# A change to a kernel

A Trainium2 kernel in Tile. Each change is traced through the code before it is run; then its result is given, and at the end why.

## The inputs

From the reference program:

~~~python
kernel_name = 'mk_adj_resnorm_d2_adj_512_050c91'
_drawn_inputs = setup_inputs
def setup_inputs(seed: int = 0):
    np.random.seed(seed)
    _w = jnp.asarray
    def _rec_inputs():
        import jax
        import jax.numpy as jnp
        _gk = jax.random.key(seed)
        x = -0.0002928 + 1 * jax.random.normal(jax.random.fold_in(_gk, 1), (3327, 512), jnp.float32)
        _a = jax.random.bernoulli(jax.random.fold_in(_gk, 2), 0.00961827, (3327, 3327))
        _af = _a.astype(jnp.float32)
        adj = _af
        return x, adj
    x, adj = _rec_inputs()
    def _L0_gnn_setup():
        import jax, jax.numpy as jnp
        import numpy as np
        N = 8192
        D = 512
        L = 2
        NEG_SLOPE = 0.01
        def _gat_layer(x, W, adj):
            proj = x @ W
            Wh, Ws = jnp.split(proj, 2, axis=-1)
            scores = Wh @ Ws.T
            a = jax.nn.softmax(scores, axis=-1) * adj
            out = a @ Wh
            out = out + x
            return jax.nn.leaky_relu(out, NEG_SLOPE)
        key = jax.random.key(seed)
        k1, k2, k3 = jax.random.split(key, 3)
        inputs = jax.random.normal(k1, (N, D), dtype=jnp.float32)
        adj = jax.random.randint(k2, (N, N), 0, 2).astype(jnp.float32)
        W_stack = jax.random.normal(k3, (L, D, 2 * D), dtype=jnp.float32) * (1.0 / np.sqrt(D))
        return {'inputs': inputs, 'adj': adj, 'W_stack': W_stack}
    _L0_gnn_all = _L0_gnn_setup()
    _L0_gnn_in = {k: v for k, v in _L0_gnn_all.items() if k in ('W_stack', )}
    del _L0_gnn_all
    def _L1_gnn_setup():
        import jax, jax.numpy as jnp
        import numpy as np
        def _bin_sign(v):
            return jnp.sign(v)
        def _bin_sign_z(v):
            return jnp.maximum(jnp.sign(v), 0.0)
        key = jax.random.key(seed)
        k1, k2, k3 = jax.random.split(key, 3)
        N, D_IN, D_OUT = (8192, 512, 512)
        x = jax.random.normal(k1, (N, D_IN), dtype=jnp.float32)
        support = jax.random.uniform(k2, (N, N), dtype=jnp.float32)
        weight = jax.random.normal(k3, (D_OUT, D_IN), dtype=jnp.float32)
        return {'x': x, 'support': support, 'weight': weight}
    _L1_gnn_all = _L1_gnn_setup()
    _L1_gnn_in = {k: v for k, v in _L1_gnn_all.items() if k in ('weight', )}
    del _L1_gnn_all
    return {
        "x": x,
        "adj": adj,
        "L0_gnn_W_stack": _L0_gnn_in["W_stack"],
        "L1_gnn_weight": _L1_gnn_in["weight"],
    }
def setup_inputs(seed=0):
    import zlib
    import numpy as np
    out = dict(_drawn_inputs(seed))
    spreads = {}
    factors = {}
    for name, (base, spread) in spreads.items():
        noise = np.random.default_rng([zlib.crc32(name.encode()), seed]).standard_normal(out[name].shape)
        drawn = base * np.exp(spread * noise) if base else spread * noise
        out[name] = jnp.asarray(drawn.astype(out[name].dtype))
    for name, factor in factors.items():
        out[name] = (out[name] * factor).astype(out[name].dtype)
    return out
~~~

## The kernel

This version passes the check below. Parts that the changes do not touch are left out, as marked.

~~~python
from contextlib import ExitStack
import concourse.bass as bass
import concourse.tile as tile
from concourse import mybir
from concourse.bass import ts
from concourse.masks import make_identity
from concourse._compat import with_exitstack
F32 = mybir.dt.float32
F16 = mybir.dt.float16
F8 = mybir.dt.float8e4
BF16 = mybir.dt.bfloat16
I32 = mybir.dt.int32
AF = mybir.ActivationFunctionType
ALU = mybir.AluOpType
AX = mybir.AxisListType
PSUM = bass.MemoryType.PSUM
P = 128
CT = 4
CW = CT * P
B = 32
HW = CW // 2
NEG_SLOPE = 0.01
EPS = 1e-5
FAR = -1e30
# ... lines 25 to 33 left out
):
    nc = tc.nc
    N, D = x.shape
    L = w_stack.shape[0]
    KD = D // P
    HD = D // 2
    NT = -(-N // P)
    NC = -(-NT // CT)
    NQ = NT // 2
    assert NT % 2 == 0 and D == 4 * P
    def rows(t):
        return min(P, N - t * P)
    def tiles_of(c):
        return range(c * CT, min(NT, (c + 1) * CT))
    def halves_of(c):
        return [g for g in (2 * c, 2 * c + 1) if g < NQ]
    def half_tiles(g):
        return (2 * g, 2 * g + 1)
    def half_cols(g):
        return g * HW, min(HW, N - g * HW)
    keep = ctx.enter_context(tc.tile_pool(name="keep", bufs=1))
    ring = ctx.enter_context(tc.tile_pool(name="ring", bufs=2))
    ops = ctx.enter_context(tc.tile_pool(name="ops", bufs=2))
    small = ctx.enter_context(tc.tile_pool(name="small", bufs=4))
    ps_ch = ctx.enter_context(tc.tile_pool(name="ps_ch", bufs=3, space=PSUM))
    ps_acc = ctx.enter_context(tc.tile_pool(name="ps_acc", bufs=4, space=PSUM))
    ps_tr = ctx.enter_context(tc.tile_pool(name="ps_tr", bufs=1, space=PSUM))
    LOOK = 2 * NQ + 4
    SBUFS = LOOK + 3
    def slot(shape, dtype, name):
        return ring.tile(shape, dtype, tag="s", bufs=SBUFS, name=name)
    ident = keep.tile([P, P], F32, name="ident")
    make_identity(nc, ident)
    ident_h = keep.tile([P, P], BF16, name="ident_h")
    nc.vector.tensor_copy(ident_h, ident)
    eps = keep.tile([P, 1], F32, name="eps")
    nc.vector.memset(eps, EPS)
    mv = keep.tile([P, NT, 2], F32, name="mv")
    nc.vector.memset(mv, 1.0)
    rstd = keep.tile([P, NT], F32, name="rstd")
    cnt = keep.tile([P, NQ * NQ], F16, name="cnt")
    nc.vector.memset(cnt, 0.0)
    pad = P - rows(NT - 1)
    there = keep.tile([P, 2], F32, name="there")
    nc.vector.reduce_sum(there[:, 0:1], ident[:, : P - pad], axis=AX.X)
    nc.vector.tensor_scalar(there[:, 1:2], there[:, 0:1], -1.0, -FAR, ALU.add, ALU.mult)
    wh = [keep.tile([P, 3, HD], F32, name=f"wh{q}") for q in range(NQ)]
# ... lines 81 to 89 left out
    def load_rows(eng, dst, src, r):
        cut = r - r % 16
        engines = eng if isinstance(eng, tuple) else (eng,)
        if cut:
            engines[0].dma_start(out=dst[:cut], in_=src[:cut])
        if cut < r:
            engines[-1].dma_start(out=dst[cut:r], in_=src[cut:r])
    def load_laid(eng, dst, src, n):
        full = n // B
        cut = (n - full * B) // 16 * 16
        for a in range(P // B):
            if full:
                eng.dma_start(
                    out=dst[ts(a, B), :full],
                    in_=src[: full * B, ts(a, P)].rearrange("(r v) f -> v r f", v=B),
                )
            for lo, hi in ((0, cut), (cut, n - full * B)):
                if lo < hi:
                    eng.dma_start(
                        out=dst[a * B + lo : a * B + hi, full],
                        in_=src[full * B + lo : full * B + hi, ts(a, P)],
                    )
    def w_rows_of(l, h, k):
        return w_stack[l, :, ts(h, D)].rearrange("(p k) n -> k p n", k=KD)[k]
    def copy_out(n, dst, src):
        if n % 2:
            nc.scalar.copy(dst, src)
        else:
            nc.vector.tensor_copy(dst, src)
    S1, S2, A11, A12, A21, A22, S3, S4 = range(8)
    B11, B21, B22, T4, T1, T2, T3 = range(7)
    def seven(lane, name, multiply, c11, c12, c21, c22, w=HW):
        pool, tag = lane
        bank, held = {}, {}
        def product(i, b, start):
            if start:
                bank[b] = pool.tile([P, HW], F32, tag=tag, name=f"p{b}_{name}")[:, :w]
            multiply(i, bank[b], start)
        def copied(i, b):
            if not held:
                two = slot([P, 2, HW], F32, f"h0_{name}"), slot([P, 2, HW], F32, f"h1_{name}")
                held.update(zip(("p1", "p5", "u2", "u3"), (t[:, e] for t in two for e in (0, 1))))
                held.update({n: t[:, :w] for n, t in held.items()})
            nc.scalar.copy(held[i], bank[b])
        def add(to, a, b):
            nc.vector.tensor_tensor(to, a, b, ALU.add)
        return [
            lambda: (product(1, "Z", True), copied("p1", "Z")),
            lambda: (product(2, "X", True), add(c11, bank["X"], held["p1"])),
            lambda: (product(6, "Z", False), copied("u2", "Z")),
            lambda: (product(5, "Y", True), copied("p5", "Y")),
            lambda: (product(7, "Z", False), copied("u3", "Z"),
                     add(c22, held["p5"], held["u3"])),
            lambda: (product(3, "Y", False), add(c12, bank["Y"], held["u2"])),
            lambda: (product(4, "Z", False), nc.scalar.copy(c21, bank["Z"])),
        ]
    LEFT = dict(zip(range(1, 8), (A11, A12, S4, A22, S1, S2, S3)))
    RIGHT = dict(zip(range(1, 8), (B11, B21, B22, T4, T1, T2, T3)))
    def sums_of(op, *four, eng=nc.vector):
        return [lambda e=e, kind=kind: eng.tensor_tensor(*e, kind) for e, kind in zip(four, op)]
    def left_sums(a11, a12, a21, a22, s1, s2, s3, s4):
        return sums_of(
            (ALU.add, ALU.subtract, ALU.subtract, ALU.subtract),
            (s1, a21, a22), (s2, s1, a11), (s3, a11, a21), (s4, a12, s2),
        )
    def right_sums(b11, b12, b21, b22, t1, t2, t3, t4):
        return sums_of(
            (ALU.subtract,) * 4, (t1, b12, b11), (t2, b22, t1), (t3, b22, b12), (t4, b21, t2)
        )
    def weave(*lists):
        at = [
            ((i + 0.5) / len(part), n, do)
            for n, part in enumerate(lists) for i, do in enumerate(part)
        ]
        for _, _, do in sorted(at, key=lambda e: e[:2]):
            do()
# ... lines 166 to 169 left out
    ROWS = NC - 2
    def turn_x(xT, a, xt):
        nc.vector.transpose(
            xT[:, :, ts(a, P)].rearrange("p k (r v) -> p r k v", v=B),
            xt.rearrange("p r (u k) -> p r k u", u=B),
        )
    def load_w(l, h, tiles=range(KD)):
        for k in tiles:
            w_rows[l, h, k] = slot([P, D], F32, f"w{h}_{l}_{k}")
            nc.sync.dma_start(out=w_rows[l, h, k], in_=w_rows_of(l, h, k))
    def part_w(l, h, k, to):
        nc.scalar.copy(
            to.rearrange("p (e c) -> p e c", c=P),
            w_rows.pop((l, h, k)).rearrange("p (c e) -> p e c", e=KD),
        )
    def left(lo, hi, sums):
        of = {A11: lo[:, :, :HD], A12: hi[:, :, :HD], A21: lo[:, :, HD:], A22: hi[:, :, HD:]}
        of.update({i: sums[:, e] for e, i in enumerate((S1, S2, S3, S4))})
        return of
    def left_w(of):
        return left_sums(*(of[i] for i in (A11, A12, A21, A22, S1, S2, S3, S4)))
    def width(c):
        return HW if len(halves_of(c)) == 2 else P
    def right_x(c, xT, t):
        w = width(c)
        lo, hi = xT[:, 0:2], xT[:, 2:4]
        of = {B11: lo[:, :, :w], B21: hi[:, :, :w], B22: hi[:, :, w : 2 * w]}
        of.update({i: e[:, :, :w] for i, e in zip((T1, T2, T3, T4), t)})
        return of, right_sums(
            of[B11], lo[:, :, w : 2 * w], *(of[i] for i in (B21, B22, T1, T2, T3, T4))
        )
    def load_xs(l, c, q):
        if len(halves_of(c)) == 2:
            groups = (S1, 4), (A22, 3)
        else:
            groups = (A11, 4),
        for i, (a, n) in enumerate(groups):
            t = ops.tile([P, 4 - i, 2, P], F32, tag=f"xs{i}", name=f"xs{i}_{l}_{c}_{q}")
            nc.sync.dma_start(out=t[:, :n], in_=xs_d[l][q][:, a : a + n])
            for e in range(n):
                xs[l, c, q, a + e] = t[:, e]
    def load_values(l, q, b12):
        nc.sync.dma_start(out=wh[q][:, 0], in_=wh_d[l][2 * q][:, :HD])
        nc.sync.dma_start(
            out=wh[q][:, 1:3], in_=wh_d[l][2 * q + 1].rearrange("p (a n) -> p a n", a=2)
        )
        nc.sync.dma_start(out=b12, in_=wh_d[l][2 * q][:, HD:])
    def project(l, pre):
        src = x if l == 0 else x1_d
        xTs, rows_of, of_x = {}, {}, {}
        def load_x(c):
            if c >= NC:
                return
            for t in tiles_of(c):
                some = src[t * P : t * P + rows(t), :]
                if c == 0:
                    xt = slot([P, D], F32, f"xr_{l}_{t}")
                    load_rows(nc.sync, xt, some, rows(t))
                else:
                    xt = slot([P, P // B, P], F32, f"xr_{l}_{t}")
                    if rows(t) < P:
                        nc.gpsimd.memset(xt[:, rows(t) // B :], 0.0)
                    load_laid(nc.sync, xt, some, rows(t))
                rows_of.setdefault(c, []).append(xt)
        def transpose_first(lane):
            pool, tag = lane
            xTs[0] = pre.tile([P, KD, CW], F32, tag="xT", bufs=2, name=f"xT_{l}_0")
            pts = [pool.tile([P, CW], F32, tag=tag, name=f"pxt_{l}_{k}") for k in range(KD)]
            xts = [t.rearrange("r (p k) -> r k p", k=KD) for t in rows_of[0]]
            for a in range(CT):
                for k in range(KD):
                    nc.tensor.transpose(pts[k][:, ts(a, P)], xts[a][:, k], ident)
            for k in range(KD):
                copy_out(k, xTs[0][:, k], pts[k])
                part_w(l, 1, k, m[:, k])
        def transpose_x(c, a):
            if a == 0:
                xTs[c] = pre.tile([P, KD, CW], F32, tag="xT", bufs=2, name=f"xT_{l}_{c}")
            turn_x(xTs[c], a, rows_of[c][a])
        def sums_x(c):
            if c < 2 or c == NC - 1:
                t = [slot([P, 2, HW], F32, f"xt_{l}_{c}_{i}") for i in range(4)]
            else:
                if "one" not in spare:
                    spare["one"] = ops.tile([P, 2, HW], F32, tag="xs1", name=f"xt_{l}")
                units = [spare_of[l][:, 2 * i : 2 * i + 2] for i in range(7)] + [spare["one"]]
                t = units[:4] if c % 2 == 0 else units[4:]
            of_x[c], do = right_x(c, xTs[c], t)
            return do
        spare = {}
        wa = pre.tile([P, KD, D], F32, tag="wa", bufs=1, name=f"wa_{l}")
        m = pre.tile([P, KD, D], F32, tag="m", bufs=1, name=f"wb_{l}")
        asum = pre.tile([P, 4, 2, HD], F32, tag="msum", bufs=1, name=f"wasum_{l}")
        if l == 0:
# ... lines 264 to 266 left out
            spare_of[l] = ops.tile([P, 14, HW], F32, tag="gs", name=f"spare_{l}")
            wsum_of[l] = ops.tile([P, 4, 2, HD], F32, tag="gs", name=f"wbsum_{l}")
            wb_of[l] = m[:, 0:2], m[:, 2:4]
        else:
            xTs[0] = x_first[l]
            of_x[0] = sums_first[l]
# ... lines 273 to 276 left out
        def products(c, name, of_w):
            w = width(c)
            n = len(halves_of(c))
            made = [slot([P, 2, HW], F32, f"{name}_{l}_{c}_{i}") for i in range(2 * n)]
            blocks = made if n == 2 else [
                t[:, :, i * P : (i + 1) * P] for t in made for i in range(2)
            ]
            of = of_x[c]
            def multiply(et):
                def go(i, bank, start):
                    for k in range(2):
                        nc.tensor.matmul(
                            bank, of_w[LEFT[i]][:, k, ts(et, P)], of[RIGHT[i]][:, k],
                            start=(start and k == 0), stop=(k == 1), skip_group_check=True,
                        )
                return go
# ... lines 293 to 297 left out
        def keys(q, lo, hi):
            s12 = slot([P, 2, 2, P], F32, f"s12_{l}_{q}")
            s34 = slot([P, 2, 2, P], F32, f"s34_{l}_{q}")
            raw = [b[:, :, ts(i, P)] for i in range(2) for b in (lo, hi)]
            a11, a12, a21, a22 = raw
            to = xs_d[l][q]
            def out(i, n, t):
                nc.gpsimd.dma_start(out=to[:, i : i + n] if n > 1 else to[:, i], in_=t)
            one, two, three, four = left_sums(
                a11, a12, a21, a22, s12[:, 0], s12[:, 1], s34[:, 0], s34[:, 1]
# ... lines 308 to 312 left out
        def queries(c, made):
            def out(i, t):
                nc.gpsimd.dma_start(out=gs_d[l][c][:, i], in_=t)
            if len(made) == 1:
                return [lambda: [out(i, t) for i, t in zip((B11, B21), made[0])]]
            (b11, b21), (b12, b22) = made
# ... lines 319 to 325 left out
        def turn_rows(t, lo, hi):
            wr = pre.tile([P, P // B, P], F32, tag="wr", bufs=3, name=f"wr_{l}_{t}")
            to = wr.rearrange("p r (u k) -> p r k u", u=B)
            for side, half in enumerate((lo, hi)):
                nc.vector.transpose(
                    to[:, :, 2 * side : 2 * side + 2],
                    half[:, :, ts(t % 2, P)].rearrange("p k (r v) -> p r k v", v=B),
                )
            def store(eng):
                for a in range(P // B):
                    eng.dma_start(
                        out=wh_d[l][t][:, ts(a, P)].rearrange("(r v) f -> v r f", v=B),
                        in_=wr[ts(a, B)],
                    )
            turned.append(store)
        def store_rows(eng=nc.sync):
            while turned:
                turned.pop(0)(eng)
        def begin_values(q):
            rows34[q] = slot([P, 2, HD], F32, f"t34_{l}_{q}")
            load_values(l, q, rows34[q][:, 0])
        def sum_values(q):
            t12, t34 = slot([P, 2, HD], F32, f"t12_{l}_{q}"), rows34.pop(q)
            for do in right_sums(
                wh[q][:, 0], t34[:, 0], wh[q][:, 1], wh[q][:, 2],
                t12[:, 0], t12[:, 1], t34[:, 0], t34[:, 1],
            ):
                do()
            nc.gpsimd.dma_start(out=ws_d[l][q][:, 0:2], in_=t12)
            nc.gpsimd.dma_start(out=ws_d[l][q][:, 2:4], in_=t34)
        rows34, turned = {}, []
        weights = [lambda k=k: part_w(l, 0, k, wa[:, k]) for k in range(KD)] + left_w(of_a)
        if l == 0:
# ... lines 359 to 362 left out
            weights = [b[2], t[2], b[3], t[3]] + weights
        else:
            weights += [
                lambda e=e: nc.scalar.copy(m[:, 2 * e : 2 * e + 2], wb_of[l][e]) for e in range(2)
            ]
        rest = []
        for c in range(NC):
            new = range(len(tiles_of(c + 1))) if c + 1 < NC else ()
            chains, made = products(c, "wsT", of_b if c or l == 0 else first_b)
            turns = [lambda a=a: transpose_x(c + 1, a) for a in new[:2]]
            if c == 0:
# ... lines 374 to 392 left out
            if c == NC - 2:
                gs_of[l] = ops.tile([P, 7, 2, HW], F32, tag="gs", name=f"gs_{l}_0")
# ... lines 395 to 398 left out
        for do in rest:
            do() if do is not store_rows else do(nc.gpsimd)
    bw = []
    def binary_weight(k, wt):
        neg = ring.tile([P, D], BF16, tag="xr", name=f"neg_w_{k}")
        nc.vector.tensor_scalar(neg, wt, 0.0, None, ALU.is_lt)
        sg = keep.tile([P, D], BF16, name=f"bw_{k}")
        nc.vector.scalar_tensor_tensor(sg, wt, 0.0, neg, ALU.is_gt, ALU.subtract)
        bw.append(sg)
    def attention(l, att):
# ... lines 409 to 414 left out
        WS = 3
        def load_gs(c, i):
            if i == 0:
                gs[c] = ops.tile([P, 7, 2, HW], F32, tag="gs", bufs=2, name=f"gs_{l}_{c}")
            if i <= (T3 if len(halves_of(c)) == 2 else B21):
                nc.sync.dma_start(out=gs[c][:, i], in_=gs_d[l][c][:, i])
        def product(c, q, bank, a, b, start):
            if start:
                ch[bank] = ps_ch.tile([P, HW], F32, tag="ch", name=f"p{bank}_{l}_{c}_{q}")
            for k in range(2):
                nc.tensor.matmul(
                    ch[bank], xs[l, c, q, a][:, k], gs[c][:, b, k],
                    start=(start and k == 0), stop=(k == 1), skip_group_check=True,
                )
        def scores(c, q, s):
# ... lines 430 to 435 left out
            def copied(name, bank):
                ch[name] = att.tile([P, HW], F32, tag=name, bufs=1, name=f"{name}_{l}_{c}_{q}")
                nc.scalar.copy(ch[name], ch[bank])
            def z1():
                product(c, q, "Z", A11, B11, True)
                copied("p1", "Z")
            def x2():
                product(c, q, "X", A12, B21, True)
            def add11():
                nc.vector.tensor_tensor(c11, ch["X"], ch["p1"], ALU.add)
            def z6():
                product(c, q, "Z", S2, T2, False)
                copied("u2", "Z")
            def y5():
                product(c, q, "Y", S1, T1, True)
                copied("p5", "Y")
            def z7():
                product(c, q, "Z", S3, T3, False)
                copied("u3", "Z")
            def add22():
                nc.vector.tensor_tensor(c22, ch["p5"], ch["u3"], ALU.add)
            def y3():
                product(c, q, "Y", S4, B22, False)
            def add12():
                nc.vector.tensor_tensor(c12, ch["Y"], ch["u2"], ALU.add)
            def z4():
                product(c, q, "Z", A22, T4, False)
                nc.scalar.copy(c21, ch["Z"])
            def direct(a, k):
                product(c, q, "D", (A11, A12, A21, A22)[2 * a + k], (B11, B21)[k], k == 0)
                if k:
                    nc.scalar.copy(lo[:, a], ch["D"])
            def maximum(i):
                t = sc[i, q]
                if q == NQ - 1 and pad:
                    nc.vector.tensor_scalar(
                        t[:, 1], t[:, 1], there[:, 0:1], there[:, 1:2], ALU.mult, ALU.add
                    )
                if q == 1:
                    top[i] = att.tile([P, 2, HW], F32, tag=f"top{i % 2}", bufs=1,
                                      name=f"top_{l}_{i}")
                    nc.vector.tensor_tensor(top[i], sc[i, 0], t, ALU.max)
                elif q > 1:
                    nc.vector.tensor_tensor(top[i], top[i], t, ALU.max)
            if s == 1:
                after.append((-0.05, lambda: maximum(mine[0])))
                if q == NQ - 1:
                    after.extend(column_max(mine[0]))
                    for i in mine[1:]:
                        for n, (_, do) in zip((2, 2, 3, 4), column_max(i)):
                            early.setdefault(v + n, []).append((0.68, do))
            if len(mine) == 1:
                return [(0.2, lambda: direct(s, 0)), (0.6, lambda: direct(s, 1))]
            if s == 0:
                return [(0.06, z1), (0.31, x2), (0.45, add11), (0.56, z6), (0.81, y5)]
            return [
                (0.02, z7), (0.2, add22), (0.35, y3), (0.5, add12), (0.68, z4),
                (0.62, lambda: maximum(mine[-1])),
            ]
        def column_max(g):
            w = HW // B
            part = small.tile([P, w], F32, tag="mxq", bufs=1, name=f"mxq_{l}_{g}")
            quad = small.tile([P, P // B, w], F32, tag="mx4", bufs=1, name=f"mx4_{l}_{g}")
            whole = small.tile([P, w], F32, tag="mx", bufs=1, name=f"mx_{l}_{g}")
            t = top[g]
            def fold():
                nc.vector.tensor_tensor(t[:, 0], t[:, 0], t[:, 1], ALU.max)
            def turn():
                nc.vector.transpose(t[:, 1], t[:, 0])
                nc.vector.reduce_max(
                    part, t[:, 1].rearrange("p (r u) -> p r u", u=B), axis=AX.X
                )
            def across():
                for a in range(P // B):
                    nc.vector.tensor_copy(quad[:B, a], part[ts(a, B)])
                nc.vector.reduce_max(
                    whole[:B], quad[:B].rearrange("p a r -> p r a"), axis=AX.X
                )
                for a in range(1, P // B):
                    nc.vector.tensor_copy(whole[ts(a, B)], whole[:B])
            def back():
                off[g] = att.tile([P, 1, HW], F32, tag=f"off{g % 2}", bufs=1,
                                  name=f"off_{l}_{g}")
                nc.vector.transpose(
                    off[g][:, 0].rearrange("p (r u) -> p r u", u=B),
                    whole.unsqueeze(2).to_broadcast([P, w, B]),
                )
                if half_cols(g)[1] < HW:
                    nc.vector.memset(off[g][:, 0, half_cols(g)[1] :], -FAR)
            return [(-0.04, fold), (0.2, turn), (0.5, across), (0.7, back)]
        def load_adj(g, q):
            i0, n = half_cols(g)
            at = att.tile([P, 2, HW], F32, tag="adj", bufs=4, name=f"adj_{l}_{g}_{q}")
            adj[g, q] = at
            def some(j, m, w=HW):
                k = j * N + i0
                if k + m * N <= N * N:
                    return adjT.rearrange("j i -> (j i)")[k : k + m * N].rearrange(
                        "(j i) -> j i", i=N
                    )[:, :w]
                return adjT[j : j + m, i0 : i0 + w]
# ... lines 537 to 551 left out
        def shift(g, q):
            s = sc[g, q]
            nc.vector.tensor_tensor(s, s, off[g].to_broadcast([P, 2, HW]), ALU.subtract)
        def exponential(g, q):
            if q == 0:
                total[g] = att.tile([P, 2, HW], F32, tag="total", name=f"total_{l}_{g}")
                nc.scalar.activation(total[g], sc[g, q], AF.Exp)
            nc.scalar.activation(sc[g, q], sc[g, q], AF.Exp)
        def running(g, q):
            if q > 0:
                nc.vector.tensor_tensor(total[g], total[g], sc[g, q], ALU.add)
        def masked(g, q):
            s = sc[g, q]
            nc.vector.tensor_tensor(s, s, adj[g, q], ALU.mult)
            sums(g, q, s)
        def halved(g, q):
            at, t = adj[g, q], adj[g, q, "b"]
            nc.scalar.copy(t[:, 0:2], at[:, :, :P], saturate=False)
            nc.scalar.copy(t[:, 2], at[:, 1, P:], saturate=False)
        def halved_sums(g, q):
            at = adj[g, q]
            t = adj[g, q, "b"] = att.tile(
                [P, 7, P], F8, tag="adj_b", bufs=3, name=f"ab_{l}_{g}_{q}"
            )
            a11, a21, a12, a22 = (at[:, k, ts(i, P)] for k in range(2) for i in range(2))
            s1, s2, s3, s4 = (t[:, i] for i in range(3, 7))
            for to, a, b, op in (
                (s1, a21, a22, ALU.add), (s2, s1, a11, ALU.subtract),
                (s3, a11, a21, ALU.subtract), (s4, a12, s2, ALU.subtract),
            ):
                nc.vector.tensor_tensor(to, a, b, op, saturate=False)
        def keep_blocks(g, q):
            nc.gpsimd.dma_start(out=adj_d[g][:, q], in_=adj.pop((g, q, "b")))
        def exact(g, q):
            at = adj.pop((g, q))
            i = g * NQ + q
            nc.vector.scalar_tensor_tensor(
                at, at, 0.0, at, ALU.is_gt, ALU.not_equal, accum_out=cnt[:, i : i + 1],
            )
        def sums(g, q, s):
            t = att.tile([P, 3, P], F32, tag="as", bufs=3, name=f"as_{l}_{g}_{q}")
            a11, a21, a12, a22 = s[:, 0, :P], s[:, 0, P:], s[:, 1, :P], s[:, 1, P:]
            s2, s3, s4 = (t[:, i] for i in range(3))
            nc.gpsimd.tensor_tensor(s3, a11, a21, ALU.subtract)
            nc.gpsimd.tensor_tensor(a21, a21, a22, ALU.add)
            nc.gpsimd.tensor_tensor(s2, a21, a11, ALU.subtract)
            nc.gpsimd.tensor_tensor(s4, a12, s2, ALU.subtract)
            asum[g, q] = a11, a12, s2, s3, a21, s4, a22
        def load_ws(g, q):
            t = att.tile([P, 4, HD], F32, tag="ws", bufs=WS, name=f"ws_{l}_{g}_{q}")
            nc.sync.dma_start(out=t, in_=ws_d[l][q])
            ws[g, q] = t
        def values(g, q):
            sc.pop((g, q))
            a = asum.pop((g, q))
            t = ws.pop((g, q))
            w = wh[q]
            b = w[:, 0], w[:, 1], t[:, 1], t[:, 2], t[:, 0], w[:, 2], t[:, 3]
            if q == 0:
                acc[g] = [
                    ps_acc.tile([P, 2, HD], F32, tag="acc", name=f"acc_{l}_{g}_{i}")
                    for i in range(4)
                ]
            def one(i):
                nc.tensor.matmul(
                    acc[g][i // 2][:, i % 2], a[i], b[i],
                    start=(q == 0 and i % 2 == 0), stop=(q == NQ - 1), skip_group_check=True,
                )
            got = [((i + 0.5) / 7, lambda i=i: one(i)) for i in range(7)]
# ... lines 621 to 626 left out
        def take_out(g, i):
            def s(name):
                out_[name] = att.tile([P, HD], F32, tag=f"o{name}", bufs=1,
                                      name=f"o{name}_{l}_{g}")
                return out_[name]
            if i == 1:
                out_[g] = [
                    ring.tile([P, D], F32, tag="h", name=f"h_{l}_{t}") for t in half_tiles(g)
                ]
            lo, hi = (out_.get(g) or (None, None))
            if i == 1:
                nc.scalar.copy(s("p1"), acc[g][0][:, 0])
                nc.vector.tensor_tensor(lo[:, :HD], acc[g][0][:, 1], out_["p1"], ALU.add)
            elif i == 3:
                nc.vector.tensor_tensor(s("u2"), acc[g][1][:, 0], out_["p1"], ALU.add)
                nc.vector.tensor_tensor(s("u3"), acc[g][1][:, 1], out_["u2"], ALU.add)
            elif i == 5:
                c12 = lo[:, HD:]
                nc.vector.tensor_tensor(c12, acc[g][2][:, 0], out_["u2"], ALU.add)
                nc.vector.tensor_tensor(hi[:, HD:], acc[g][2][:, 0], out_["u3"], ALU.add)
                nc.vector.tensor_tensor(c12, acc[g][2][:, 1], c12, ALU.add)
            elif i == 6:
                nc.vector.tensor_tensor(hi[:, :HD], acc[g][3][:, 0], out_["u3"], ALU.add)
        def finish(g):
            sm = total[g][:, 0]
            nc.gpsimd.tensor_tensor(sm, sm, total[g][:, 1], ALU.add)
            pz = ps_tr.tile([P, 2, P], F32, tag="tr", name=f"pz_{l}_{g}")
            rz = small.tile([P, 2], F32, tag="rz", name=f"rz_{l}_{g}")
# ... lines 655 to 657 left out
            def norm():
                for i in range(2):
                    nc.tensor.transpose(pz[:, i], sm[:, ts(i, P)], ident)
                nc.vector.reduce_sum(rz, pz, axis=AX.X)
                nc.vector.reciprocal(rz, rz)
            def fetch(i):
                t = mine[i]
                span = slice(t * P, t * P + rows(t))
                for name, src in (("xres", x1_d), ("x0", x)) if last else (("xres", x),):
                    xr = ring.tile([P, D], F32, tag="xr", name=f"{name}_{l}_{t}")
                    load_rows(nc.sync, xr, src[span, :], rows(t))
                    held[i, name] = xr
            def residual(i):
# ... lines 671 to 679 left out
                if last:
                    nc.vector.tensor_tensor(hh[:r], hh[:r], held[i, "x0"][:r], ALU.add)
                load_rows(nc.gpsimd, h_d[span, :] if last else x1_d[span, :], hh, r)
            def sign(i):
                t, hh = mine[i], hs[i]
                r = rows(t)
                st = small.tile([P, 6], F32, tag="bn", name=f"bn_{t}")
                nc.vector.bn_stats(st[:r], hh[:r])
                nc.vector.bn_aggr(mv[:r, t, :], st[:r])
                ba = held[i] = att.tile([P, D], BF16, tag="ba", bufs=1, name=f"ba_{t}")
                nc.vector.tensor_scalar(ba[:r], hh[:r], mv[:r, t, 0:1], None, ALU.is_gt)
                if g < NQ - 2:
                    nc.gpsimd.dma_start(out=ba_d[t], in_=ba)
            def lay(i):
                bt = held[i] = ring.tile([P, P // B, P], BF16, tag="xr", name=f"bt_{mine[i]}")
                load_laid(nc.sync, bt, ba_d[mine[i]], P)
            def turn(i):
                r = rows(mine[i])
                if g < NQ - 2:
                    bt = held[i]
                    held[i] = att.tile([P, KD, P], BF16, tag="baT", bufs=1,
# ... lines 701 to 707 left out
                pt = ps_tr.tile([P, KD, P], BF16, tag="tr", name=f"pbt_{mine[i]}")
                for k in range(KD):
                    nc.tensor.transpose(pt[:, k, :r], by_tile[:r, k], ident_h[:r, :r])
                held[i] = att.tile([P, KD, P], BF16, tag="baT", bufs=1, name=f"baT_{mine[i]}")
                nc.scalar.copy(held[i][:, :, :r], pt[:, :, :r])
            def linear(i):
                t = mine[i]
                r = rows(t)
                pw = ps_tr.tile([P, D], F32, tag="tr", name=f"pxw_{t}")
# ... lines 717 to 720 left out
                if g >= NQ - 2:
                    nc.scalar.copy(xw[t][:r], pw[:r])
                    return
                xh = att.tile([P, D], F16, tag="ba", bufs=1, name=f"xwh_{t}")
                nc.scalar.copy(xh[:r], pw[:r])
                load_rows(nc.gpsimd, xw_d[t], xh, r)
            fetch(0)
            if not last:
                return [norm, lambda: residual(0), lambda: fetch(1), lambda: None,
                        lambda: residual(1)]
            free = [] if g == NQ - 1 else [lambda: None]
            if g < NQ - 2:
                return [
                    norm, lambda: residual(0), lambda: sign(0), lambda: lay(0), lambda: None,
                    lambda: (turn(0), fetch(1)), lambda: linear(0), lambda: residual(1),
                    lambda: sign(1), lambda: lay(1), lambda: None, lambda: turn(1),
                    lambda: linear(1),
                ]
            return [
                *(free if g == NQ - 2 else []), norm, lambda: residual(0), lambda: (sign(0), fetch(1)), *free,
                lambda: turn(0), lambda: linear(0), lambda: residual(1), lambda: sign(1), *free,
                lambda: turn(1), lambda: linear(1),
            ]
        def begin_values(q):
            t = ws["new", q] = att.tile([P, 4, HD], F32, tag="ws", bufs=WS, name=f"wn_{l}_{q}")
            load_values(l, q, t[:, 2])
        def sum_values(q):
            t = ws.pop(("new", q))
            for do in right_sums(
                wh[q][:, 0], t[:, 2], wh[q][:, 1], wh[q][:, 2], *(t[:, i] for i in range(4))
            ):
                do()
            nc.gpsimd.dma_start(out=ws_d[l][q], in_=t)
# ... lines 754 to 758 left out
        if last:
            wts = {}
            def load_weight(k):
                wts[k] = ring.tile([P, D], F32, tag="h", name=f"wT_{k}")
                nc.sync.dma_start(out=wts[k], in_=weightT.rearrange("(p k) n -> k p n", k=KD)[k])
# ... lines 764 to 768 left out
        else:
            end = len(ahead) - LOOK
            parts, laid, n = [], [], len(steps)
            def place(v, at, do):
                early.setdefault(v, []).append((at, do))
            def begin_w():
                spare_of[l + 1] = ops.tile([P, 14, HW], F32, tag="gs", name=f"spare_{l + 1}")
                wsum_of[l + 1] = ops.tile([P, 4, 2, HD], F32, tag="gs", name=f"wbsum_{l + 1}")
                wb_of[l + 1] = [
                    ops.tile([P, 2, D], F32, tag="xs0", name=f"wb{e}_{l + 1}") for e in range(2)
                ]
                x_first[l + 1] = spare_of[l + 1][:, : 2 * KD].rearrange(
                    "p (k a) w -> p k (a w)", k=KD
                )
            def load_first(a):
                laid.append(slot([P, P // B, P], F32, f"xr_{l + 1}_{a}"))
                load_laid(nc.sync, laid[-1], x1_d[ts(a, P), :], P)
            def sums_of_first():
                t = [slot([P, 2, HW], F32, f"xt_{l + 1}_0_{i}") for i in range(4)]
                sums_first[l + 1], do = right_x(0, x_first[l + 1], t)
                parts.extend(do)
# ... lines 790 to 806 left out
            for i in range(4):
                place(n - 3 + i // 2, 0.6 + i % 2 / 10, lambda: parts.pop(0)())
        first = NQ * (NQ - 3) - 4
        mine = [i for i, e in enumerate(steps) if e[1] % L == l]
        late = [i for i in mine if i >= first][::-1]
        alone = list(range(11 - LOOK, -2, 2))
        room = [i for i, e in enumerate(steps[:first]) if e[1] % L != l and 3 <= e[1] < 10]
        places = alone + [
            room[n * len(room) // (len(late) - len(alone))] for n in range(len(late) - len(alone))
        ]
        blocks = {i: steps[i] for i in mine if i < first}
        blocks.update({i: steps[j] for i, j in zip(places, late)})
        later, after = [], []
        first_products = NQ * NQ - EARLY
        for v in range(-LOOK - 4, len(steps)):
            u = v + LOOK
            if 0 <= v + WS - 1 < len(steps):
                load_ws(*steps[v + WS - 1])
            if 0 <= v + 4 < len(steps):
                load_adj(*steps[v + 4])
            if v + 4 in blocks and (v + 4 < 0 or blocks[v + 4] != steps[v + 4]):
                load_adj(*blocks[v + 4])
            if 4 <= u + 2 < len(ahead):
                c, q, h = ahead[u + 2]
                if h == 0:
                    load_xs(l, c, q)
            c, i = divmod(u - 7, 2 * NQ)
            if 0 <= c < NC - 1 and i % 2 == 0 and i // 2 < 7:
                load_gs(c + 1, i // 2)
            work, after = after, []
            if 0 <= v + 3 < len(steps):
                s3 = steps[v + 3]
                work += [(0.0, lambda: shift(*s3)), (0.12, lambda: exponential(*s3))]
            if 0 <= v + 2 < len(steps):
                s2 = steps[v + 2]
                work += [(0.01, lambda: running(*s2)), (0.4, lambda: masked(*s2))]
            if v + 2 in blocks:
                of = blocks[v + 2]
                work += [
                    (0.6, lambda: halved_sums(*of)), (0.62, lambda: exact(*of)),
                    (0.61, lambda: halved(*of)),
                ]
                after.append((0.5, lambda of=of: keep_blocks(*of)))
            if later:
                work += [(0.7, later.pop(0))]
            if 0 <= u < len(ahead):
                work += scores(*ahead[u])
            if v >= 0:
                work += values(*steps[v])
            work += early.get(v, [])
            if last and 0 <= v - first_products < EARLY:
                p = v - first_products
                work += [(0.5, lambda i=i: aggregate(0, 0, p, i)) for i in BANKS[0]]
            for _, do in sorted(work, key=lambda e: e[0]):
                do()
            if v >= 0 and steps[v][1] == NQ - 1:
                later += finish(steps[v][0])
            if last:
                load_products(v)
        if not last:
            for do in later:
                do()
            return
        fill = [
            (g, b, p, i) for g, b in ((0, 1), (0, 2), (1, 0), (1, 1), (1, 2), (1, 3))
            for p in range(EARLY) for i in BANKS[b]
        ]
        for e, (n, do) in enumerate(zip((4, 16, 44, 8, 10, 12, 12, 8, 7), later)):
            do()
            if e == 6:
                product_sums(EARLY)
            for e in fill[:n]:
                aggregate(*e)
            fill = fill[n:]
        for e in fill:
            aggregate(*e)
        finale(att)
    JL = 2
    NS = -(-NQ // JL)
    EARLY = NQ - 2
    XH = NT // 2
    BANKS = (0, 1), (2, 3), (4, 5), (6,)
    BLOCKS = 0, 1, 4, 5, 3, 6, 2
    xw, xw_tiles, xt, ah, po = {}, [], {}, {}, {}
    def load_products(v):
        first = NQ * (NQ - 3), NQ * NQ - 16
        if v in first:
            xh = ops.tile([P, XH, D], F16, tag="gs", name=f"xw_{len(xw_tiles)}")
            xw_tiles.append(xh)
            for a in range(XH):
                xw[len(xw)] = xh[:, a]
        if v == first[1] and rows(NT - 1) < P:
            nc.gpsimd.memset(xw[NT - 1], 0.0)
        for t in range(2 * NQ - 4):
            g, i = divmod(t, 2)
            made = (g + 1) * NQ - 1 + (7, 13)[i]
            if v == max(made + 3, first[t // XH] + t % XH):
                nc.sync.dma_start(out=xw[t], in_=xw_d[t])
        p = v - NQ * (NQ - 1) - 2
        if 0 <= p < EARLY:
            product_sums(p)
        n = v - NQ * NQ + 3 * NS
        if 0 <= n < 3 * NS:
            load_aggregate(*divmod(n, NS))
    def product_sums(p):
        x1, x2 = xw[2 * p], xw[2 * p + 1]
        xt[p] = wh[p].bitcast(F16).rearrange("p a n -> p (a n)")[:, : 4 * HD].rearrange(
            "p (i n) -> p i n", i=4
        )
        for do in right_sums(
            x1[:, :HD], x1[:, HD:], x2[:, :HD], x2[:, HD:], *(xt[p][:, i] for i in range(4))
        ):
            do()
    def load_aggregate(g, s):
        n = min(JL, NQ - s * JL)
        t = slot([P, JL, 7, P], F8, f"ahl_{g}_{s}")
        nc.sync.dma_start(out=t[:, :n], in_=adj_d[g][:, s * JL : s * JL + n])
        for p in range(n):
            ah[g, s * JL + p] = t[:, p]
    def aggregate(g, b, p, i):
        if p == 0 and (i == BANKS[b][0] or (g, i) == (NQ - 1, 5)):
            pool, tag = (ps_acc, "acc") if g % 2 else (ps_ch, "ch") if b < 3 else (ps_tr, "tr")
            if g == NQ - 1 and i == 5:
                (pool, tag), b = (ps_acc, "acc"), 4
            po[g, b] = pool.tile([P, 2, HD], F32, tag=tag, name=f"agg_{g}_{b}")
        x1, x2, t = xw[2 * p], xw[2 * p + 1], xt.get(p)
        if i < 2:
            of = (x1, x2)[i][:, :HD]
        else:
            of = (t[:, 1], t[:, 2], t[:, 0], x2[:, HD:], t[:, 3])[i - 2]
        own = (g, i) == (NQ - 1, 5)
        nc.tensor.matmul(
            po[g, 4 if own else b][:, i % 2], ah[g, p][:, BLOCKS[i]], of,
            start=(p == 0 and (own or i % 2 == 0)), stop=(p == NQ - 1), skip_group_check=True,
        )
    def finale(att):
        g0 = NQ - 1
        c_of, h_of, tmp, out_of = {}, {}, {}, {}
        nmean = small.tile([P, NT], F32, tag="nmean", bufs=1, name="nmean")
        bad = small.tile([P, 1], F32, tag="bad", bufs=1, name="bad")
        flag = small.tile([1, 1], F32, tag="flag", bufs=1, name="flag")
        flag_i = small.tile([1, 1], I32, tag="flag_i", bufs=1, name="flag_i")
        def constants():
            nc.scalar.activation(rstd, mv[:, :, 1], AF.Sqrt, bias=eps)
            nc.vector.reciprocal(rstd, rstd)
            nc.vector.tensor_scalar(nmean, mv[:, :, 0], -1.0, None, ALU.mult)
        def load_h(g):
            for t in half_tiles(g):
                h = h_of[t] = att.tile([P, D], F32, tag="adj", bufs=4, name=f"ho_{t}")
                load_rows(nc.sync, h, h_d[t * P : t * P + rows(t), :], rows(t))
        def standard(t):
            h = h_of[t][: rows(t)]
            r = rows(t)
            nc.scalar.activation(h, h, AF.Identity, bias=nmean[:r, t : t + 1])
            nc.scalar.activation(h, h, AF.Identity, scale=rstd[:r, t : t + 1])
        def take_out(g, b):
            def s(name):
                tmp[name] = att.tile([P, HD], F32, tag=f"o{name}", bufs=1, name=f"a{name}_{g}")
                return tmp[name]
            if b == 0:
                c_of[g] = [ring.tile([P, D], F32, tag="h", name=f"c_{t}") for t in half_tiles(g)]
            lo, hi = c_of[g]
            k = po[g, b]
            if b == 0:
                nc.scalar.copy(s("p1"), k[:, 0])
                nc.vector.tensor_tensor(lo[:, :HD], k[:, 1], tmp["p1"], ALU.add)
            elif b == 1:
                nc.vector.tensor_tensor(s("u2"), k[:, 0], tmp["p1"], ALU.add)
                nc.vector.tensor_tensor(s("u3"), k[:, 1], tmp["u2"], ALU.add)
            elif b == 2:
                c12 = lo[:, HD:]
                nc.vector.tensor_tensor(c12, k[:, 0], tmp["u2"], ALU.add)
                nc.vector.tensor_tensor(c12, k[:, 1], c12, ALU.add)
                nc.vector.tensor_tensor(hi[:, HD:], k[:, 0], tmp["u3"], ALU.add)
            else:
                nc.vector.tensor_tensor(hi[:, :HD], k[:, 0], tmp["u3"], ALU.add)
        def moments(t, c, tag=""):
            r = rows(t)
            h = h_of[t][:r]
            nc.vector.scalar_tensor_tensor(h, c[:r], 0.0, h, ALU.max, ALU.add)
            st = small.tile([P, 6], F32, tag="bn", name=f"bo{tag}_{t}")
            nc.vector.bn_stats(st[:r], h)
            m2 = small.tile([P, 2], F32, tag="mv2", name=f"mo{tag}_{t}")
            nc.vector.bn_aggr(m2[:r], st[:r])
            rs = small.tile([P, 1], F32, tag="rs", name=f"rs{tag}_{t}")
            nc.scalar.activation(rs[:r], m2[:r, 1:2], AF.Sqrt, bias=eps[:r])
            out_of[t] = m2, rs
        def scaled(t, *engines):
            r = rows(t)
            h = h_of[t][:r]
            m2, rs = out_of[t]
            nc.vector.reciprocal(rs[:r], rs[:r])
            nc.vector.tensor_scalar(h, h, m2[:r, 0:1], rs[:r], ALU.subtract, ALU.mult)
            load_rows(engines, out[t * P : t * P + r, :], h, r)
        def check():
            pb = ps_tr.tile([1, P], F32, tag="tr", name="pbad")
            nc.tensor.transpose(pb, bad, ident)
            nc.vector.reduce_max(flag, pb, axis=AX.X)
            nc.vector.tensor_copy(flag_i, flag)
        product_sums(NQ - 1)
        constants()
        load_h(0)
        for g in range(NQ):
            todo = [
                (b, p, i) for b in range(4) for p in range(NQ) for i in BANKS[b]
                if g > 1 or (g, b) == (0, 3) or p >= EARLY
            ]
            if g == NQ - 1:
# ... lines 1015 to 1017 left out
            work = [
                ((n + 0.5) / len(todo), lambda e=e: aggregate(g, *e))
                for n, e in enumerate(todo)
            ]
            done = {b: (n + 1) / len(todo) for n, (b, p, i) in enumerate(todo)}
            t1, t2 = half_tiles(g)
            if g + 3 < NQ:
# ... lines 1025 to 1041 left out
            if g > 0:
                u1, u2 = half_tiles(g - 1)
                work += [
                    (0.05, lambda: take_out(g - 1, 3)),
                    (0.12 if g == NQ - 1 else 0.08, lambda: scaled(u1, nc.gpsimd)),
                    (0.1, lambda: moments(u2, c_of[g - 1][1])),
                    (0.2, lambda: scaled(u2, nc.gpsimd)),
                ]
            for _, do in sorted(work, key=lambda e: e[0]):
                do()
        inexact = nc.values_load(flag_i[0:1, 0:1], min_val=0, max_val=2 * CW)
        with tc.If(inexact < 1) as cmp:
            t1, t2 = half_tiles(g0)
            lo, hi = 0, 1
            st = small.tile([P, 2, 6], F32, tag="be", bufs=1, name="be")
            def half(side):
                h = h_of[t1][:, ts(side, HD)]
                nc.vector.scalar_tensor_tensor(
                    h, c_of[g0][0][:, ts(side, HD)], 0.0, h, ALU.max, ALU.add
                )
                nc.vector.bn_stats(st[:, side], h)
            def both():
                m2 = small.tile([P, 2], F32, tag="mv2", name="me")
                nc.vector.bn_aggr(m2, st)
                rs = small.tile([P, 1], F32, tag="rs", name="re")
                nc.scalar.activation(rs, m2[:, 1:2], AF.Sqrt, bias=eps)
                out_of[t1] = m2, rs
# ... lines 1069 to 1071 left out
            c1, c2 = c_of[g0]
            nc.vector.tensor_tensor(c2[:, :HD], po[g0, 3][:, 0], tmp["u3"], ALU.add)
            nc.vector.tensor_tensor(c2[:, HD:], po[g0, 2][:, 0], tmp["u3"], ALU.add)
            moments(t2, c2, "e")
            nc.vector.tensor_tensor(c1[:, HD:], po[g0, 2][:, 0], tmp["u2"], ALU.add)
            r = rows(t2)
            m2, rs = out_of[t2]
            nm = small.tile([P, 1], F32, tag="nm", bufs=1, name="nm")
            nc.vector.tensor_scalar(nm[:r], m2[:r, 0:1], -1.0, None, ALU.mult)
            nc.vector.reciprocal(rs[:r], rs[:r])
            h = h_of[t2][:r]
            nc.scalar.activation(h, h, AF.Identity, bias=nm[:r])
            nc.scalar.activation(h, h, AF.Identity, scale=rs[:r])
            load_rows((nc.sync, nc.gpsimd), out[t2 * P : t2 * P + r, :], h, r)
            nc.vector.tensor_tensor(c1[:, HD:], po[g0, 4][:, 1], c1[:, HD:], ALU.add)
            half(hi)
            both()
            scaled(t1, nc.sync)
        with cmp.Else():
            for t in range(NT):
                r = rows(t)
                pf = ps_acc.tile([P, D], F32, tag="acc", name=f"aggf_{t}")
                for j in range(NT):
# ... lines 1095 to 1099 left out
                    xf = slot([P, D], F32, f"xwf_{t}_{j}")
                    nc.vector.tensor_copy(xf[: rows(j)], xw[j][: rows(j)])
                    nc.tensor.matmul(
                        pf[:r], at[: rows(j), :r], xf[: rows(j)],
                        start=(j == 0), stop=(j == NT - 1),
                    )
                h = h_of[t] = att.tile([P, D], F32, tag="adj", bufs=4, name=f"hf_{t}")
# ... lines 1107 to 1110 left out
    for l in range(L):
        with tc.tile_pool(name=f"pre{l}", bufs=1, reuse_waits="tile") as pre:
            with tc.manual_schedule():
                project(l, pre)
        with tc.tile_pool(name=f"att{l}", bufs=2, reuse_waits="tile") as att:
            with tc.manual_schedule():
                attention(l, att)
_OUTS = [((3327, 512), "float32")]
def kernel(**inputs):
# ... lines 1120 to 1132 left out
    for name, a in laid.items():
        a = _np.ascontiguousarray(a)
        arrays[f"in_{name}_dram"] = a
        args.append(nc.dram_tensor(f"in_{name}_dram", a.shape, _mybir.dt.from_np(a.dtype), kind="ExternalInput").ap())
    for i, (shape, dtype) in enumerate(_OUTS):
        dt = _mybir.dt.from_np(_np.dtype(dtype))
        args.append(nc.dram_tensor(f"out_{i}_dram", shape, dt, kind="ExternalOutput").ap())
# ... lines 1140 to 1144 left out
~~~

## The check

Each version is built for the chip and then run in the instruction-level simulator with its race detector on. The run must end, and the outputs must be finite and agree with the reference within bounds. A version can fail by a data race, a semaphore race, a deadlock, NaN or inf, wrong values, a read of memory that it has not written, or a refusal by the build. The simulator fills memory that was never written with NaN and refuses most reads of bytes that still belong to an earlier tile. Tile gives a tile its slot at its first write; tiles of one tag take their slots in the order in which the code first writes them, while other ready work may be reordered; a deadlock over slots is found when the kernel is built.

## Change 1, to the kernel above

~~~diff
--- before.py
+++ after.py
@@ -887,7 +887,7 @@
     XH = NT // 2
     BANKS = (0, 1), (2, 3), (4, 5), (6,)
     BLOCKS = 0, 1, 4, 5, 3, 6, 2
-    xw, xw_tiles, xt, ah, po = {}, [], {}, {}, {}
+    xw, xw_tiles, xt, ah, po, room = {}, [], {}, {}, {}, {}
     def load_products(v):
         first = NQ * (NQ - 3), NQ * NQ - 16
         if v in first:
@@ -903,16 +903,26 @@
             if v == max(made + 3, first[t // XH] + t % XH):
                 nc.sync.dma_start(out=xw[t], in_=xw_d[t])
         p = v - NQ * (NQ - 1) - 2
-        if 0 <= p < EARLY:
+        if XH // 2 <= p < EARLY:
+            product_sums(p)
+        p, odd = divmod(v - first[0] - XH - 1, 2)
+        if 0 <= p < XH // 2 and not odd:
             product_sums(p)
         n = v - NQ * NQ + 3 * NS
         if 0 <= n < 3 * NS:
             load_aggregate(*divmod(n, NS))
     def product_sums(p):
         x1, x2 = xw[2 * p], xw[2 * p + 1]
-        xt[p] = wh[p].bitcast(F16).rearrange("p a n -> p (a n)")[:, : 4 * HD].rearrange(
-            "p (i n) -> p i n", i=4
-        )
+        if p < 4:
+            if p % 2 == 0:
+                room[0] = ops.tile([P, 2, 4, HD], F16, tag="xs0", name=f"xsum_{p}")
+            xt[p] = room[0][:, p % 2]
+        elif p < XH // 2:
+            xt[p] = ops.tile([P, 4, HD], F16, tag="xs1", name=f"xsum_{p}")
+        else:
+            xt[p] = wh[p].bitcast(F16).rearrange("p a n -> p (a n)")[:, : 4 * HD].rearrange(
+                "p (i n) -> p i n", i=4
+            )
         for do in right_sums(
             x1[:, :HD], x1[:, HD:], x2[:, :HD], x2[:, HD:], *(xt[p][:, i] for i in range(4))
         ):
~~~

### Trace

1. The diff, hunk by hunk.
   - Hunk 1 adds a dict `room` in the kernel's outer scope.
   - Hunk 2a: `load_products` now calls `product_sums(p)` at the old time only for `XH // 2 <= p < EARLY`. A new clock, `divmod(v - first[0] - XH - 1, 2)`, serves p below `XH // 2`.
   - Hunk 2b: `product_sums` puts p = 0..3 into F16 tiles of `ops` tag "xs0", two p per tile. It puts p = 4, 5 into tag "xs1", and the rest stay in `wh[p]`.
   - No PSUM bank is touched, and no explicit semaphore.

2. Constants. N = 3327 gives NT = 26, NQ = 13, NC = 7, XH = 13, EARLY = 11 and LOOK = 30. `first` is (130, 153) and `XH // 2` is 6. `load_products` runs only if `last`, at the end of each iteration v. `attention` also assigns a name `room`, but that is its own local list. `product_sums` is defined outside it and sees the dict, so the names do not collide.

3. Old clock: p = v - 158, so p = 6..10 fall at v = 164..168. `values(12, p)`, which reads `wh[p]`, runs at v = 156 + p, two iterations earlier. That half of the change keeps its former order. p = 11 and 12 still come from `attention` and `finale`, and take the `else` branch.

4. New clock: v - 144 = 2p, so p = 0 falls at v = 144, p = 1 at 146, p = 2 at 148, p = 3 at 150, p = 4 at 152 and p = 5 at 154. Negative p is excluded by `0 <= p`. Are the inputs there? `xw[t]` for t below 13 is loaded at `max(made + 3, 130 + t)`. For t = 0, made is 19 and the load is at 130. For t = 11, made is 90 + 1 * 0 + 13 - 7 at most under 100, and the load is at 141. p = 5 reads `xw[10]` and `xw[11]` at 154, so each read follows its load.

5. The figure for made at t = 11 in step 4 is badly written. With g = 5 and i = 1 it is 6 * 13 - 1 + 13 = 90. The load remains at 141.

6. Sizes. "xs0" in `load_xs` is `[P, 4, 2, P]` F32, 4096 bytes a partition. The new `[P, 2, 4, HD]` F16 is also 4096. "xs1" is 3072 at its largest, against 2048 for `[P, 4, HD]` F16. No slot grows. The operands are F16 SBUF tensors on VectorE and later moving matmul operands of the dtype used before, so legality is unchanged.

7. "xs1" for p = 4, 5. Who else holds it at v = 152? In `load_xs`, c = 6 has a single half (g = 12, as g = 13 is not below NQ), so `groups = (A11, 4),` and only "xs0" is written. The last "xs1" tiles belong to c = 5, whose scores end at u = 155, v = 125. Both slots are free by 152, and that suspicion closes on the `else` branch of `load_xs`.

8. "xs0" for p = 0..3. Which tiles are live? The definition of `ahead` is left out, but the printed timing fixes it. `c, q, h = ahead[u + 2]` with two calls `s` per (c, q) gives index 26c + 2q + h, 182 entries. For c = 6 the last score is then at u = 181, v = 151. Column max comes through `after` at v = 152, and `shift` of step 156 comes at v = 153, exactly in time.

9. So the loads of c = 6 are `(6, 9)` at v = 142, `(6, 10)` at 144, `(6, 11)` at 146 and `(6, 12)` at 148, all "xs0". Their readers, `direct` on PE, run at v = 144–145, 146–147, 148–149 and 150–151. The pool is `tc.tile_pool(name="ops", bufs=2)` and `load_xs` passes no other `bufs`, so there are two slots.

10. First writes of "xs0" in code order: (6,9), (6,10), xsum_0 at the end of 144, (6,11) at 146, (6,12) at 148, xsum_2 at the end of 148. xsum_0 must take the slot of (6,9), whose last reader is `direct(1, 1)` at v = 145. Does PE need later VectorE work to reach it? `values` of step 145 needs `masked` from v = 143, and the "D" banks are released by ScalarE copies of earlier iterations. An engine-wise schedule gets through here, with VectorE waiting.

11. How long does xsum_0 stay? `aggregate` reads `xt[0]` and `xt[1]` for `i >= 2`, which begins only after the loop, in `fill` and in `finale`, up to g = 12. The slot never returns within the loop. The remaining slot must serve (6,10), (6,11), (6,12) and xsum_2 in turn.

12. (6,11) waits on SP for PE at v = 147. `ws` of step 147 was loaded at v = 145 and its adjacency at 143, so PE gets there. (6,12) waits for PE at v = 149, whose `ws` was loaded at 147, ahead of it on SP. `lay(0)` of g = 10 falls at v = 146, also ahead of (6,12). These two waits resolve.

13. xsum_2 is written by VectorE at the end of v = 148, into the slot that (6,12) holds. That tile's last reader is `direct(1, 1)` in iteration 151, at position 0.6. What does PE need before it? `values(*steps[151])` puts `one(0)` at 0.5/7, about 0.07, ahead of 0.6. It reads `sc` of step 151 after `masked(*s2)`, which is issued at `v + 2 = 151`, so in iteration 149.

14. `masked` is `nc.vector.tensor_tensor(s, s, adj[g, q], ALU.mult)`, a VectorE instruction that the code places after `product_sums(2)`. The body runs under `tc.manual_schedule()`, so VectorE keeps the written order, and the Trainium skill states that VectorE's queue is strict FIFO. The cycle is: xsum_2's write waits for (6,12)'s release; the release waits for PE's `direct` at 151; PE first waits for `values` of step 151; and that waits for `masked(151)` behind xsum_2 on VectorE.

15. Could another slot break it? xsum_0 is held by reads that come after the loop, and (6,12) must be first written before xsum_2. Could reordering break it? It could if `masked` of iteration 149 were moved ahead of the blocked `product_sums(2)`, which a manual schedule is not expected to do. A build that allocates strictly in program order fails even sooner, at xsum_0 in step 10.

16. Weighing. Times, sizes, dtypes and "xs1" hold. The "xs0" reuse starts seven iterations before the last reader of that tag, with one of its two slots kept for good. The first fault met is a slot cycle between VectorE and PE, which the build should report as a deadlock. The remaining doubt is whether the scheduler may hoist VectorE work past the blocked write.

Verdict before the run: it deadlocks (chance of passing: 17 in 100).

### Result

The version deadlocked.

~~~text
DeadlockException: Deadlock detected!
Tile xsum_2_19585 (needed by I-19586, InstTensorTensor from kernel.py::149) is waiting for a slot of tag 'xs0' of pool 'ops' (bufs=2); all of that tag's slots are held by xs0_1_6_12_19553, xsum_0_19447.
If the tiles on a line above must be live at the same time, raise bufs= for their tag or give some of them another tag.
  line 1150, in kernel: with _tile.TileContext(nc) as tc:
~~~

## Trying a fix

Steps 13 and 14 found this: xsum_2, first written at the end of iteration 148, needs the slot that xs0_1_6_12 keeps until `direct` at 151, and xsum_0 holds the other. The second "xs0" pair must start after 151; "xs1" can hold p = 2 and 3.

~~~diff
--- before.py
+++ after.py
@@ -914,5 +914,5 @@
     def product_sums(p):
         x1, x2 = xw[2 * p], xw[2 * p + 1]
-        if p < 4:
+        if p in (0, 1, 4, 5):
             if p % 2 == 0:
                 room[0] = ops.tile([P, 2, 4, HD], F16, tag="xs0", name=f"xsum_{p}")
~~~

The clock stays. p = 2 and 3 take the two "xs1" slots at 148 and 150, idle since 125, so `masked` of iteration 149 proceeds. xsum_4 first writes "xs0" at the end of 152, after the `direct` of 151, whose inputs come earlier on VectorE. The message shows xsum_0 and xs0_1_6_12 placed. Sizes still fit. The risk is a left-out user of either tag in the tail, since these tiles stay live into `finale`; that looks unlikely. Chance of passing: 87 in 100.

The patched version passed the check.

The run confirms that the new tag choice, with every time kept, clears the deadlock. It does not test the placement of each p alone, and the patched version was not run on a chip. The patch cures the fault and gives up no part of the change. Leaving p = 2 and 3 in "xs0" and starting them after 151 may also do, but that was not run. The "must start after 151" above is too strict: xsum_0 is first written at the end of 144, before the last reader of (6,9) at 145, and the build got past it. One forecast clause is wrong: `direct` reads `xs` and `gs`, which DMAs load; VectorE's `masked` feeds `values`, ahead of it on PE.

## Why change 1 failed

When all slots of its tag are held, a new tile's first write waits until a holder's last reader is done, and `tc.manual_schedule()` keeps each engine's written order, so such a write may not stand ahead of work which that reader's engine needs first. Before the change "xs0" in this layer's `attention` held only DMA loads, each read on PE soon after, and the sums went into `wh[p]`, whose reads in `values` were past and which needs no slot.

On a chip. The build stops while the instructions are being ordered, so no program exists and nothing reaches a chip.

The trace in hindsight. Steps 11, 13 and 14 decided it. One false count: step 4, "made is 90 + 1 * 0 + 13 - 7", is 96; the value is 6 * 13 - 1 + 13 = 90, as step 5 says, and the load stays at 141. Step 11 is loose on one index: for `i` = 5 `aggregate` reads `x2[:, HD:]`, not `xt`; the other `i >= 2` do read it, so its conclusion stands. The message answers the doubts of steps 15 and 16: it does not name `masked`, but a deadlock at xsum_2 fits `masked` not being hoisted past the blocked write, and the build got past xsum_0, so the earlier failure at that tile did not occur, as step 10 held. The timing of `ahead` in step 8 was inferred, its definition being left out; the holder in the message agrees with it, and so does the pass of the patched version. The order inside `values` is also partly left out.

To carry over. When long-lived tiles are moved into a tag with few slots under a manual schedule, list that tag's first writes in code order. For each one, check that neither the last reader of the slot it must take nor anything ahead of that reader on its engine needs work queued behind that write.
